# A change to a kernel

A Trainium2 kernel in raw Bass. Each change is traced through the code before it is run; then its result is given, and at the end why.

## The inputs

From the reference program:

~~~python
kernel_name = 'mk_sandwich_d1_jaxref_r8_4e9f6f'
~~~

The reference program's inputs, by name, type and shape:

~~~text
L0_attn_x: float32 [8, 256, 256]
L0_attn_w_down_q: float32 [192, 256]
L0_attn_b_down_q: float32 [192]
L0_attn_w_up_q: float32 [256, 192]
L0_attn_b_up_q: float32 [256]
L0_attn_w_down_kv: float32 [64, 256]
L0_attn_b_down_kv: float32 [64]
L0_attn_w_up_k: float32 [256, 64]
L0_attn_b_up_k: float32 [256]
L0_attn_w_up_v: float32 [256, 64]
L0_attn_b_up_v: float32 [256]
L0_attn_wq_r: float32 [256, 192]
L0_attn_bq_r: float32 [256]
L0_attn_wk_r: float32 [256, 64]
L0_attn_bk_r: float32 [256]
L0_attn_wo: float32 [256, 256]
L0_attn_bo: float32 [256]
L0_ffn_router_w: float32 [8, 256]
L0_ffn_gate_up_proj: float32 [8, 256, 1024]
L0_ffn_down_proj: float32 [8, 512, 256]
L0_ffn_shared_gate_w: float32 [256, 512]
L0_ffn_shared_up_w: float32 [256, 512]
L0_ffn_shared_down_w: float32 [512, 256]
~~~

## The kernel

This version passes the check below. Parts that the changes do not touch are left out, as marked.

~~~python
from contextlib import ExitStack
import numpy as np
import concourse.bass as bass
from concourse import mybir
F32 = mybir.dt.float32
BF16 = mybir.dt.bfloat16
I32 = mybir.dt.int32
ALU = mybir.AluOpType
ACT = mybir.ActivationFunctionType
AX = mybir.AxisListType
ds = bass.ds
P = 128
B, S, D = 8, 256, 256
NH, HD = 16, 16
DQ, DKV = 192, 64
E, I = 8, 512
NT = B * S // P
TB = S // P
KT = D // P
# ... lines 20 to 25 left out
NPART = 3
# ... lines 27 to 29 left out
K_SLOTS = (0, 0, 0, 1, 1, 2)
Q_SLOTS = (0, 1, 2, 0, 1, 0)
NSLOT = len(K_SLOTS)
ROWS = NSLOT * HD
MROWS = ROWS + NPART
HT = P // HD
WARM_ONES = 54
WLEN = KT * 2 * I + (I // P) * D
C_ID, C_TRI, C_ROPE, C_SEL = 0, 128, 256, 512
# ... lines 39 to 45 stand in the diff
    t = np.zeros((P, C_END), np.float32)
    t[:, C_ID:C_ID + P] = np.eye(P)
# ... lines 48 to 55 left out
    for top in SIDE.values():
        for f in range(ROT):
            t[top + f, C_ROPE:C_ROPE + S] = cos[:, f // 2]
# ... lines 59 to 70 stand in the diff
    x_tok = nc.dram_tensor("x_tok", [NT * P, D], F32, kind="Internal").ap()
    x_sc = nc.dram_tensor("x_sc", [NT * P, D], F32, kind="Internal").ap()
    y_exp = nc.dram_tensor("y_exp", [NR * P, D], F32, kind="Internal").ap()
    with ExitStack() as ctx:
        def sb(name, shape, dt=F32):
            return ctx.enter_context(nc.sbuf_tensor(name, shape, dt))
        def sem(name):
            return ctx.enter_context(nc.semaphore(name))
        wall = sb("wall", [P, E + 1, WLEN])
        x_sb = sb("x_sb", [P, NT, D])
        cst = sb("cst", [P, C_END])
        wd_sb = sb("wd_sb", [P, KT, D])
        wq_sb = sb("wq_sb", [P, KT, 2 * D])
        wkv_sb = sb("wkv_sb", [P, 3 * D])
        wrp_sb = sb("wrp_sb", [P, KT, P])
# ... lines 86 to 92 stand in the diff
        pv = sb("pv", [P, 4096])
        spare3 = wall[:, E - 3, :]
# ... lines 95 to 98 left out
        qf = spare[:, 0:512].rearrange("p (m c) -> p m c", m=2)
# ... lines 100 to 102 left out
        ctT = (spare[:, 2048:2560].rearrange("p (k c) -> p k c", k=KT),
# ... lines 104 to 111 left out
        parts = {"q": sb("parts_q", [P, NPART, 2, S], BF16), "k": sb("parts_k", [P, NPART, 2, S], BF16)}
        full = {"q": qf, "k": kf}
        nmax = sb("nmax", [P, 2, TB, NH // 2])
# ... lines 115 to 161 left out
        def xr(j, n=1):
            t = (spare if j < HOME else pv)[:, D * j:D * (j + n)]
# ... lines 164 to 169 stand in the diff
        cmp_h = flat_parts["k"].bitcast(F32)[:, 0:EARLY * (NT - 1)].rearrange("p (n k) -> p n k", n=EARLY)
        bank = [ctx.enter_context(nc.psum_tensor(f"bank{i}", [P, 512], F32)) for i in range(8)]
        st_bank, sm_bank, av_bank, w0, w1, w2 = bank[0:2], bank[2:4], bank[4], bank[5], bank[6], bank[7]
# ... lines 173 to 175 left out
            return (bank[6], bank[4])[n]
# ... lines 177 to 191 stand in the diff
            in_stats in_aggr in_var in_rstd at_stats at_aggr at_var at_rstd
# ... lines 193 to 197 left out
        sm = {n: sem(n) for n in names}
        def counted(value):
            return not isinstance(value, int) or value > 0
        block = ctx.enter_context(nc.Block())
        NLOAD = 3
        MOVED = {"A_R": 2, "A_T": 2, "A_Q": 3, "A_QK": 4, "M1": 4, "A_ev0": 6, "A_ev1": 6,
                 "A_khigh": 8, "A_qhigh": 8, "N_v": 9,
                 "M0": 12}
# ... lines 206 to 230 stand in the diff
            ahead = AHEAD[name.split("_")[0]]
# ... lines 232 to 242 stand in the diff
                steps[name](int(n), int(n) % 2)
        def run_slot(b, par, head, steps, order, last, behind):
# ... lines 245 to 263 left out
        def run_attention(eng, head, steps, order, last, behind=lambda *_: None):
# ... lines 265 to 271 stand in the diff
                run_slot(b, b % 2, head, steps, order, last, behind)
        def nothing(*_):
# ... lines 274 to 304 left out
        @block.sync
# ... lines 306 to 341 stand in the diff
            def xn2_store(b, par):
# ... lines 343 to 389 left out
            steps = {"A_stack": stack(0), "N_stack": stack(1), "E_store": xn2_store, "SM": nothing,
# ... lines 391 to 411 left out
        def _(pool):
            pool.memset(neg_half[:, :], -0.5).then_inc(sm["setup_pool"], 1)
            pool.memset(inv_e[:, :], float(np.exp(-1.0))).then_inc(sm["setup_pool"], 1)
            pool.wait_ge(sm["setup_pool"], 2)
            def power(name, count, out_ap, in_ap, n):
                if counted(count):
                    pool.wait_ge(sm[f"{name}_var"], count)
# ... lines 419 to 447 stand in the diff
                if counted(2 * b + half):
                    pool.wait_ge(sm["mT_ps"], 2 * b + half)
# ... lines 450 to 452 left out
                pool.tensor_tensor(res, src, mparts[:, :, 0, :], ALU.subtract).then_inc(sm["m_parts"], 1)
# ... lines 454 to 462 left out
            steps = {
# ... lines 464 to 466 left out
                "A_klow": lambda b, par: low("k", b), "A_qlow": lambda b, par: low("q", b),
# ... lines 468 to 477 stand in the diff
                     15: ("D_power2",)}
# ... lines 479 to 532 left out
            for c in (HALF - 2, HALF - 1):
# ... lines 534 to 547 stand in the diff
                                  .rearrange("p (n c) -> p n c", c=P),
                                  ones_bf[0:MROWS - ROWS, :].unsqueeze(1)
                                  .to_broadcast([MROWS - ROWS, NH * S // P, P])).then_inc(sm["ones_rows"], 16)
            def xnT_copy(b, par):
                act.wait_ge(sm["xnT_ps"], b + 1)
                act.activation(xnT, two(xnT_bank(b)), ACT.Copy).then_inc(sm["xnT_sb"], 1)
            def ct_copy(b, par):
# ... lines 555 to 557 left out
                if b == 0:
                    act.wait_ge(sm["wd_in"], 32)
                for m in range(2):
                    act.activation(ctT[par][:, m, :], two(ct_bank(b))[:, m, :], ACT.Identity, bias=bcol[:, m:m + 1]
                                   ).then_inc(sm["ct_sb"], 1)
            def qk_copy(m):
# ... lines 564 to 603 stand in the diff
                    act.wait_ge(sm["m_rows0"], 16 * (b + 1))
# ... lines 605 to 607 left out
# ... lines 608 to 614 stand in the diff
                if counted(2 * b):
# ... lines 616 to 624 left out
            def aT_copy(b, par):
# ... lines 626 to 629 left out
            def xn2T_copy(b, par):
# ... lines 631 to 633 left out
                act.activation(xn2T[:, :, :], two(router_bank(b)), ACT.Copy).then_inc(sm["xn2T_sb"], 1)
            steps = {
                "B_xnT": xnT_copy, "B_ct": ct_copy, "A_ev0": qk_copy(0), "A_ev1": qk_copy(1),
                "A_khigh": first_high, "A_qhigh": lambda b, par: high("q", b),
# ... lines 638 to 648 stand in the diff
            def xT_copy(seq, p):
                act.wait_ge(sm["xT_ps"], seq + 1)
                act.activation(xT[:, p, :], fx[:, 0:KT * P], ACT.Copy).then_inc(sm["xT_sb"], 1)
# ... lines 652 to 682 left out
        def _(dve):
# ... lines 684 to 696 stand in the diff
                    dve.memset(v_aug[:, p, :, :, HD:2 * HD], 1.0).then_inc(sm["setup_dve"], 1)
# ... lines 698 to 701 left out
                dve.sem_inc(sm["passed"], 1)
# ... lines 703 to 705 left out
            def a_stats(b, par):
# ... lines 707 to 716 left out
            def a_norm(b, par):
# ... lines 718 to 721 left out
                for t in range(TB):
                    dve.scalar_tensor_tensor(xn[:, t, :], tiles(t), mv["in"][:, t, 0:1],
                                             rstd["in"][:, t:t + 1].to_broadcast([P, D]),
                                             ALU.subtract, ALU.mult).then_inc(sm["xn_ready"], 1)
            def rope(b, par):
                dve.wait_ge(sm["r_ps"], b + 1)
                if counted(b):
# ... lines 729 to 747 stand in the diff
                    dve.wait_ge(sm["attn_w2"], 16 * 4)
                dve.wait_ge(sm["v_ps"], b + 1)
# ... lines 750 to 759 stand in the diff
                                  ALU.max, negate=True).then_inc(sm["sm_max"], 1)
            def divide(t):
                def f(b, par):
                    dve.wait_ge(sm["avT_ps"], 2 * b + t + 1)
                    o = w2[:, :].rearrange("p (h c) -> p h c", c=2 * HD)
                    dve.reciprocal(rec[:, :], o[:, :, HD]).then_inc(sm["rec_ready"], 1)
                    dve.wait_ge(sm["rec_ready"], 2 * b + t + 1)
                    if counted(b):
                        dve.wait_ge(sm["aT_ps"], b)
                    dve.tensor_tensor(a_sb[:, t, :].rearrange("p (h c) -> p h c", c=HD), o[:, :, 0:HD],
                                      rec[:, :].unsqueeze(2).to_broadcast([P, NH, HD]), ALU.mult
                                      ).then_inc(sm["a_ready"], 1)
# ... lines 772 to 794 left out
            def d_xn2(b, par):
# ... lines 796 to 801 left out
                for t in range(TB):
                    dve.scalar_tensor_tensor(xn2[:, t, :], tiles(t), mv2[:, TB * b + t, 0:1],
                                             rstd2[:, TB * b + t:TB * b + t + 1].to_broadcast([P, D]),
                                             ALU.subtract, ALU.mult).then_inc(sm["xn2_ready"], 1)
            def d_router(b, par):
                dve.wait_ge(sm["rt_ps"], b + 1)
                dve.tensor_copy(logits[:, ds(TB * b, TB), :],
# ... lines 809 to 816 stand in the diff
                     6: ("D_div0",), 8: ("D_div1", "B_norm",), 9: ("N_v",), 11: ("D_y",),
# ... lines 818 to 900 left out
            def way_back(n, par):
                chain(dve.scalar_tensor_tensor(base[:, :], base[:, :], float(P), low[:, :], ALU.mult, ALU.add))
# ... lines 903 to 910 stand in the diff
                dve.tensor_scalar(xr(j)[:, 0, :], x_sb[:, j, :], mv2[:, j, 0:1], gain[:, j:j + 1],
                                  ALU.subtract, ALU.mult).then_inc(sm["xr_ready"], 1)
# ... lines 913 to 957 left out
                dve.sem_inc(sm["passed"], 1)
# ... lines 959 to 961 left out
                dve.sem_inc(sm["passed"], 1)
# ... lines 963 to 971 left out
        def _(pe):
            ident = cst[:, C_ID:C_ID + P]
            def products(out_ap, pairs):
                for n, (lhsT, rhs) in enumerate(pairs):
                    last = pe.matmul(out_ap, lhsT, rhs, start=(n == 0), stop=(n == len(pairs) - 1))
                return last
            def turn(out_ap, in_ap):
                return pe.transpose(out_ap, in_ap, ident)
            def warm_bf(b, par):
# ... lines 981 to 999 stand in the diff
                        last = turn(two(xnT_bank(b))[:, k, P * t:P * t + P], xn[:, t, P * k:P * k + P])
                last.then_inc(sm["xnT_ps"], 1)
            def a_ct(b, par):
                if b == 0:
                    pe.wait_ge(sm["wd_in"], 32)
# ... lines 1005 to 1016 left out
            def a_rope(b, par):
                if b == 0:
                    pe.wait_ge(sm["attn_w"], 16 * NLOAD)
                if b == 1 or b == 2:
                    pe.wait_ge(sm["k_sb"], 2 * b)
                pe.wait_ge(sm["ct_sb"], 2 * b + 2)
                products(w0[:, 0:S], [(wrp_sb[:, k, :], ctT[par][:, k, :]) for k in range(KT)]
# ... lines 1024 to 1033 stand in the diff
                              start=(m == 0), stop=False, skip_group_check=True)
            def a_qk(b, par):
                pe.wait_ge(sm["rope_sb"], b + 1)
                qr, kr = slice(0, DKV), slice(DKV, P)
# ... lines 1038 to 1042 left out
                pe.matmul(two(w1)[:, 0, :], cst[qr, C_SEL:C_SEL + P], rope_t[qr, :],
# ... lines 1044 to 1070 stand in the diff
                    if b == B - 1:
                        pe.wait_ge(sm["k_sb"], 2 * B)
# ... lines 1073 to 1083 left out
            def quad(b, par, g):
                pe.wait_ge(sm["exp_done"], NH * b + QUAD * g + QUAD)
                if g % 2 == 0:
                    if counted(2 * b + g // 2):
# ... lines 1088 to 1093 stand in the diff
                                         v_aug[:, par, k, QUAD * g + c, :],
                                         probs[g % 2][:, c, S * k:S * k + S],
                                         start=(k == 0), stop=(k == TB - 1))
                last.then_inc(sm["av_done"], 1)
# ... lines 1098 to 1103 stand in the diff
                    pe.wait_ge(sm["m_rows1"], 16 * (b + 1))
                if counted(NH * b + h - 1):
# ... lines 1106 to 1113 stand in the diff
                    return
# ... lines 1115 to 1119 left out
                def f(b, par):
                    if t == 0:
                        pe.wait_ge(sm["o_copied"], 2 * b + 2)
                        if b == B - 2:
                            pe.wait_ge(sm["mT_sb"], 2 * B - 1)
                        elif b == B - 1:
                            pe.wait_ge(sm["y_ready"], b)
                        elif b >= 1:
                            pe.wait_ge(sm["logits_sb"], b)
                        else:
                            pe.wait_ge(sm["mT_sb"], 4)
                    else:
                        pe.wait_ge(sm["a_ready"], 2 * b + 1)
                    for g in range(4):
                        last = turn(w2[:, P * g:P * g + P], o_sb[:, g, P * t:P * t + P])
                    last.then_inc(sm["avT_ps"], 1)
# ... lines 1136 to 1163 left out
            def d_router(b, par):
                pe.wait_ge(sm["xn2T_sb"], b + 1)
                for t in range(TB):
# ... lines 1167 to 1173 stand in the diff
                     "M1": lambda b, par: m_turn(b, par, 1), "D_avT0": av_turn(0), "D_avT1": av_turn(1),
# ... lines 1175 to 1223 left out
            def gate_and_up(seq, p, kind):
                w, _ = gate_up_of(kind, seq)
# ... lines 1226 to 1237 left out
                def f(s, p):
                    if k == 0:
                        pe.wait_ge(sm["w_in"], 16 * (2 * (E - LATE) + 3))
                        pe.wait_ge(sm["xT_sb"], s + 1)
                        pe.wait_ge(sm["sm_max"], NH * B)
                    last = pe.matmul((fg, fu)[r][:, :], xT[:, p, P * k:P * k + P],
                                     wall[:, E, 2 * I * k + I * r:2 * I * k + I * r + I],
                                     start=(k == 0), stop=(k == KT - 1))
                    if k == KT - 1:
                        last.then_inc(sm[("g_ps", "u_ps")[r]], 1)
                return f
            def shared_half(r):
                def f(s, p):
                    pe.wait_ge(sm["xT_sb"], s + 1)
                    pe.wait_ge(sm[("sg_sb", "h_sb")[r]], s)
                    products((fg, fu)[r][:, :], [(xT[:, p, P * k:P * k + P],
                                                  wall[:, E, 2 * I * k + I * r:2 * I * k + I * r + I])
                                                 for k in range(KT)]).then_inc(sm[("g_ps", "u_ps")[r]], 1)
# ... lines 1256 to 1284 left out
            def body(seq, n, p, kinds):
# ... lines 1286 to 1291 left out
                _, w = gate_up_of(kind, seq)
# ... lines 1293 to 1301 left out
def kernel(**inputs):
# ... lines 1303 to 1318 left out
    wkv = np.concatenate([padded(head_minor(g["L0_attn_w_up_k"].T), P - DKV),
                          padded(head_minor(unturned(wk_r)), P - DKV),
                          padded(g["L0_attn_w_up_v"].T, P - DKV)], 1)
# ... lines 1322 to 1332 stand in the diff
        "x": g["L0_attn_x"].reshape(B * S, D),
# ... lines 1334 to 1355 left out
~~~

## The check

Each version is built for the chip and then run in the instruction-level simulator with its race detector on. The run must end, and the outputs must be finite and agree with the reference within bounds. A version can fail by a data race, a semaphore race, a deadlock, NaN or inf, wrong values, a read of memory that it has not written, or a refusal by the build. The simulator fills memory that was never written with NaN and refuses most reads of bytes that still belong to an earlier tile.

## Change 1, to the kernel above

~~~diff
--- before.py
+++ after.py
@@ -39,7 +39,8 @@
 C_DESC, C_TILE, C_LE, C_LT, C_ROW, C_NUM = 640, 648, 664, 728, 792, 793
 ROT = 10
 SIDE = {"q": 0, "k": DKV}
-C_END = C_NUM + P
+C_EVEN, C_ODD, C_SELH = C_NUM + P, C_NUM + P + 1, C_NUM + P + 2
+C_END = C_SELH + P
 def head_minor(a):
     return np.moveaxis(a.reshape(*a.shape[:-1], -1, HT, HD), -1, -2).reshape(a.shape)
 def constants():
@@ -59,12 +60,15 @@
             t[top + ROT + f, C_ROPE:C_ROPE + S] = sin[:, f // 2] * (1 if f % 2 else -1)
             for r in (f, ROT + f):
                 t[top + r, C_SEL + HT * f] = 1.0
+                t[top + r, C_SELH + f] = 1.0
     t[:, C_DESC:C_DESC + E] = E - np.arange(E)
     t[:, C_TILE:C_TILE + NT] = P * np.arange(NT)
     t[:, C_LE:C_LE + E * E] = (np.arange(E)[None, :] <= np.arange(E)[:, None]).reshape(-1)
     t[:, C_LT:C_LT + E * E] = (np.arange(E)[None, :] < np.arange(E)[:, None]).reshape(-1)
     t[:, C_ROW] = np.arange(P)
     t[:, C_NUM:C_NUM + P] = np.arange(P)
+    t[:, C_EVEN] = np.arange(P) // HD % 2 == 0
+    t[:, C_ODD] = np.arange(P) // HD % 2 == 1
     return t
 def program(nc, x, const, w_down, w_q, w_kv, w_rope, w_out, w_router, bias_col, bias_v, bias_o,
             gate_up, down, sh_gate, sh_up, sh_down, out):
@@ -86,7 +90,7 @@
         rope_t = sb("rope_t", [P, S])
         wo_sb = sb("wo_sb", [P, KT, D])
         wr_sb = sb("wr_sb", [P, KT, E])
-        bcol = sb("bcol", [P, 12])
+        bcol = sb("bcol", [P, 20])
         bv_sb = sb("bv_sb", [P, D])
         bo_sb = sb("bo_sb", [P, D])
         stacks = sb("stacks", [P, 2, 2, NH, S], BF16)
@@ -164,6 +168,14 @@
             return t.rearrange("p (n c) -> p n c", n=n)
         lows = [wq_sb[:, k, D * c:D * (c + 1)].bitcast(BF16).rearrange("p (n r) -> p n r", n=4)
                 for k in range(KT) for c in range(2)]
+        early = wall[:, E - 4, :]
+        qh, kh_even, kh_odd = (early[:, 512 * n:512 * n + 512].rearrange("p (m c) -> p m c", m=2) for n in range(3))
+        parts_1 = {k: early[:, 1536 + 768 * n:2304 + 768 * n].bitcast(BF16).rearrange("p (a m c) -> p a m c", a=NPART, m=2)
+                   for n, k in enumerate("qk")}
+        wq_h = wall[:, E - 5, 0:512].rearrange("p (k c) -> p k c", k=KT)
+        wk_h = wall[:, E - 5, 512:768]
+        def parts_of(k, b):
+            return parts_1[k] if b == 1 else parts[k]
         flat_parts = {k: parts[k][:, :, :, :].rearrange("p a b c -> p (a b c)") for k in "qk"}
         in_tile = flat_parts["q"][:, 0:NT * NR].rearrange("p (n t) -> p n t", n=NT)
         in_tile2 = flat_parts["q"][:, NT * NR:3 * NT * NR].rearrange("p (n a t) -> p n a t", n=NT, a=2)
@@ -177,15 +189,22 @@
         def two(t):
             return t[:, :].rearrange("p (a c) -> p a c", a=2)
         def xnT_bank(b):
-            return {1: st_bank[0], 2: av_bank}.get(b, w0)
+            return av_bank if b == 1 else w0
         def ct_bank(b):
-            return st_bank[1] if b == 1 else w1
+            return w2 if b == 1 else w1
+        def v_bank(b):
+            return st_bank[1] if b == 0 else w1
+        def first_bank(u):
+            return (sm_bank[0], sm_bank[1], av_bank)[u % 3]
+        def first_head(u):
+            half, n = u // 8, u % 8
+            return half, 2 * (n % 4) + n // 4
         def m_bank(b, half):
             return w0 if (b, half) == (B - 1, 1) else w2
         def router_bank(b):
             return w1 if b in (B - 3, B - 2) else w2
         names = """passed x0_in x1_in x2_in x_in wd_in attn_w attn_w2 const_in ones_rows
-            xn_ready xnT_ps xnT_sb ct_ps ct_sb r_ps rope_sb qk_ps k_sb q_sb v_ps v_ready kh qh k_res q_res km qm kl ql stacked0 stacked1
+            ident_in hw_sb hqk_ps hq_sb hk_sb xn_ready xnT_ps xnT_sb ct_ps ct_sb r_ps rope_sb qk_ps k_sb q_sb v_ps v_ready kh qh k_res q_res km qm kl ql stacked0 stacked1
             sm_ps sm_max m_parts mT_ps mT_sb m_rows0 m_rows1 st_ready exp_done av_done o_copied
             avT_ps rec_ready a_ready aT_ps aT_sb wo_ps y_ready yn_ready x1_ready xn2_ready xn2_out
             xn2T_ps xn2T_sb rt_ps logits_sb setup_pool setup_dve bias_sum id_ready
@@ -206,25 +225,31 @@
         AHEAD = {"B": 3, "A": 2, "N": 1, "M0": 1, "M1": 0, "C": 0, "D": -1, "E": -2}
         PROLOGUE = ((0, "O_rows W_ones B_stats B_power B_norm B_xnT"),
                     (1, "B_stats B_power B_norm"),
-                    (0, "B_ct A_ones A_R A_T A_Q A_QK"),
+                    (0, "A_ones B_ct"),
                     (1, "B_xnT"),
-                    (0, "A_ev0 F0_khigh F0_qhigh F0_kres F0_qres A_ev1 F0_kmid F0_qmid F0_klow F0_qlow"),
+                    (0, "H_w A_R A_T A_Q A_QK H_Q H_QK A_ev0 A_ev1 A_khigh A_qhigh H_q0 H_k0 A_kres A_kmid"),
                     (1, "B_ct"),
-                    (0, "F0_stack A_stack N_v W_stacks"),
-                    (2, "B_stats B_power B_norm"),
-                    (0, "F1_khigh F1_qhigh F1_kres S0 S1 F1_qres"),
-                    (1, "A_R A_T"),
-                    (0, "F1_kmid F1_qmid F1_klow"),
-                    (1, "A_Q"),
-                    (0, "S2 S3 F1_qlow N_stack"),
+                    (0, "A_qres A_qmid H_q1 A_klow A_qlow A_stack S0 S1 S2"),
+                    (1, "A_R"),
+                    (0, "S3"),
+                    (1, "A_T A_Q"),
+                    (0, "S4 H_k1 S5"),
                     (1, "A_QK"),
-                    (2, "B_xnT"),
-                    (0, "S4 S5 S6 S7 W_max M0 W_rows"),
-                    (1, "A_ev0 F0_khigh F0_qhigh F0_kres F0_qres A_ev1 F0_kmid F0_qmid F0_klow F0_qlow"),
-                    (1, "A_stack F1_khigh F1_qhigh F1_kres F1_qres"))
-        FIRST_ROW = {0: ((1, "F1_kmid F1_qmid F1_klow F1_qlow"), (2, "B_ct B_ct1"))}
-        def split_of(b, m=1):
-            return 2 * b + m + 1 if b < 2 else b + 3
+                    (0, "S6 S7 N_v S8 S9"),
+                    (1, "A_ev0 A_ev1"),
+                    (0, "S10 M0 S11"),
+                    (2, "B_stats B_power"),
+                    (1, "A_khigh A_qhigh A_kres A_qres A_kmid A_qmid A_klow A_qlow A_stack"),
+                    (0, "S12 S13"),
+                    (2, "B_norm B_xnT"),
+                    (0, "S14 S15"))
+        FIRST_ROW = {0: ((2, "B_ct B_ct1"),)}
+        def place(h):
+            return 2 * (h % HT) + h // HT
+        def half_of(t, m):
+            return t.rearrange("p (h m) c -> p h m c", m=2)[:, :, m, :]
+        def stacked_of(m, b):
+            return ("stacked0", b + 1) if m == 0 or b < 2 else ("stacked1", b - 1)
         def exists(b):
             return not isinstance(b, int) or 0 <= b < B
         def step_of(steps, name, b, par):
@@ -232,11 +257,11 @@
             if exists(b + ahead):
                 steps[name](b + ahead, (par + ahead) % 2)
         def units(b, h):
-            if not (isinstance(b, int) and b == 0):
+            if b:
                 return ((1, h),)
-            if h < 4:
-                return (0, 2 * h + 8), (0, 2 * h + 9)
-            return ((1, h - 4),) if h < 12 else ((1, 2 * h - 16), (1, 2 * h - 15))
+            if h < 6:
+                return ()
+            return ((1, 2 * h - 12), (1, 2 * h - 11)) if h < 12 else ((1, h),)
         def play(steps, text):
             for word in text.split():
                 name, n = word.split(":")
@@ -265,7 +290,7 @@
             for n, names in PROLOGUE:
                 for name in names.split():
                     if name[0] == "S":
-                        steps["SM"](0, 0, int(name[1]))
+                        steps["SM"](0, 0, int(name[1:]))
                     elif name in steps:
                         steps[name](n, n % 2)
             for b in range(B):
@@ -306,36 +331,42 @@
         def _(sp):
             x_t = x.rearrange("(n p) d -> p n d", p=P)
             sp.dma_start(x_sb[:, 0:TB, :], x_t[:, 0:TB, :]).then_inc(sm["x0_in"], 16)
-            sp.dma_start(cst[:, :], const).then_inc(sm["const_in"], 16)
-            sp.dma_start(wd_sb[:, :, :], w_down.rearrange("(k p) n -> p k n", p=P)).then_inc(sm["wd_in"], 16)
-            sp.dma_start(bcol[:, :], bias_col).then_inc(sm["wd_in"], 16)
+            sp.dma_start(cst[:, C_ID:C_ID + P], const[:, C_ID:C_ID + P]).then_inc(sm["ident_in"], 16)
             sp.dma_start(x_sb[:, TB:2 * TB, :], x_t[:, TB:2 * TB, :]).then_inc(sm["x1_in"], 16)
-            sp.dma_start(wkv_sb[:, :], w_kv).then_inc(sm["attn_w"], 16)
-            sp.dma_start(wrp_sb[:, :, :], w_rope.rearrange("(k p) n -> p k n", p=P)).then_inc(sm["attn_w"], 16)
-            sp.dma_start(wq_sb[:, :, :], w_q.rearrange("(k p) n -> p k n", p=P)).then_inc(sm["attn_w"], 16)
+            sp.dma_start(cst[:, C_ID + P:C_END], const[:, C_ID + P:C_END]).then_inc(sm["const_in"], 16)
             sp.dma_start(x_sb[:, 2 * TB:3 * TB, :], x_t[:, 2 * TB:3 * TB, :]).then_inc(sm["x2_in"], 16)
             sp.dma_start(bv_sb[:, :], bias_v.partition_broadcast(P)[:, 0, :]).then_inc(sm["attn_w2"], 16)
             sp.dma_start(bo_sb[:, :], bias_o.partition_broadcast(P)[:, 0, :]).then_inc(sm["attn_w2"], 16)
             sp.dma_start(wo_sb[:, :, :], w_out.rearrange("(k p) n -> p k n", p=P)).then_inc(sm["attn_w2"], 16)
             sp.dma_start(wr_sb[:, :, :], w_router.rearrange("(k p) n -> p k n", p=P)).then_inc(sm["attn_w2"], 16)
             sp.dma_start(x_sb[:, 3 * TB:NT, :], x_t[:, 3 * TB:NT, :]).then_inc(sm["x_in"], 16)
+            def whole(b):
+                for part in range(NPART):
+                    for side, key, slots, sems in ((1, "k", K_SLOTS, ("kh", "km", "kl")),
+                                                   (0, "q", Q_SLOTS, ("qh", "qm", "ql"))):
+                        sp.wait_ge(sm[sems[part]], b + 1)
+                        for r, slot in enumerate(slots):
+                            if slot == part:
+                                sp.dma_start(
+                                    stacks[HD * r:HD * r + HD, b, side, :, :].rearrange("d h c -> d (h c)"),
+                                    parts_of(key, b)[:, part, :, :],
+                                ).then_inc(sm["stacked0"], 16)
             def stack(m):
                 def f(b, par):
-                    before = NH * (b - 2) + 8 * (m + 1)
-                    if counted(before):
-                        sp.wait_ge(sm["st_ready"], before)
-                        sp.sem_inc(sm["passed"], 1)
-                    first = b == 0 and m == 0
+                    if b < 2:
+                        if m == 0:
+                            whole(b)
+                        return
+                    sp.wait_ge(sm["st_ready"], NH * (b - 2) + 8 * (m + 1))
+                    sp.sem_inc(sm["passed"], 1)
                     for side, key, slots, sems in ((1, "k", K_SLOTS, ("kh", "km", "kl")),
                                                    (0, "q", Q_SLOTS, ("qh", "qm", "ql"))):
                         for part in range(NPART):
-                            if first and key == "q" and part < 2:
-                                continue
-                            sp.wait_ge(sm[sems[part]], split_of(b, m))
+                            sp.wait_ge(sm[sems[part]], b + 1)
                             for r, slot in enumerate(slots):
                                 if slot == part:
                                     sp.dma_start(
-                                        stacks[HD * r:HD * r + HD, par, side, 8 * m:8 * m + 8, :],
+                                        half_of(stacks[HD * r:HD * r + HD, b % 2, side, :, :], m),
                                         parts[key][:, part, m, :],
                                     ).then_inc(sm[f"stacked{m}"], 16)
                 return f
@@ -419,29 +450,13 @@
                 pool.tensor_tensor(out_ap, in_ap, neg_half[:, 0:1].to_broadcast([P, n]), ALU.pow
                                    ).then_inc(sm[f"{name}_rstd"], 1)
             def residual(k, b):
-                pool.wait_ge(sm[f"{k}h"], split_of(b))
-                pool.tensor_tensor(full[k], full[k], parts[k][:, 0, :, :], ALU.subtract
+                pool.wait_ge(sm[f"{k}h"], b + 1)
+                pool.tensor_tensor(full[k], full[k], parts_of(k, b)[:, 0, :, :], ALU.subtract
                                    ).then_inc(sm[f"{k}_res"], 1)
             def low(k, b):
-                pool.wait_ge(sm[f"{k}m"], split_of(b))
-                pool.tensor_tensor(parts[k][:, 2, :, :], full[k], parts[k][:, 1, :, :], ALU.subtract
+                pool.wait_ge(sm[f"{k}m"], b + 1)
+                pool.tensor_tensor(parts_of(k, b)[:, 2, :, :], full[k], parts_of(k, b)[:, 1, :, :], ALU.subtract
                                    ).then_inc(sm[f"{k}l"], 1)
-            def half_residual(k, m):
-                def f(b, par):
-                    if k == "q" and b == 0:
-                        return
-                    pool.wait_ge(sm[f"{k}h"], split_of(b, m))
-                    pool.tensor_tensor(full[k][:, m, :], full[k][:, m, :], parts[k][:, 0, m, :], ALU.subtract
-                                       ).then_inc(sm[f"{k}_res"], 1)
-                return f
-            def half_low(k, m):
-                def f(b, par):
-                    if k == "q" and b == 0:
-                        return
-                    pool.wait_ge(sm[f"{k}m"], split_of(b, m))
-                    pool.tensor_tensor(parts[k][:, 2, m, :], full[k][:, m, :], parts[k][:, 1, m, :], ALU.subtract
-                                       ).then_inc(sm[f"{k}l"], 1)
-                return f
             def m_split(b, par, half):
                 n = 8 * b + 4 * half
                 pool.wait_ge(sm["sm_max"], NH * b + 8 * (half + 1))
@@ -468,10 +483,6 @@
                 "D_power": lambda b, par: power("at", b + 1, rstd["at"][:, :], var["at"][:, :], TB),
                 "D_x1": add_x,
                 "D_power2": lambda b, par: power("ff", b + 1, rstd2[:, ds(TB * b, TB)], var["ff"][:, :], TB),
-                "F0_kres": half_residual("k", 0), "F0_qres": half_residual("q", 0),
-                "F1_kres": half_residual("k", 1), "F1_qres": half_residual("q", 1),
-                "F0_klow": half_low("k", 0), "F0_qlow": half_low("q", 0),
-                "F1_klow": half_low("k", 1), "F1_qlow": half_low("q", 1),
                 "SM": nothing}
             order = {0: ("M1",), 6: ("B_power",), 8: ("A_kres", "M0",),
                      9: ("A_qres",), 10: ("A_klow",), 11: ("A_qlow",), 12: ("D_power",), 13: ("D_x1",),
@@ -534,14 +545,29 @@
                 plus_x(c, c % 2)
         @block.scalar
         def _(act):
-            def first_stack(b, par):
-                for part, name in ((0, "qh"), (1, "qm")):
-                    act.wait_ge(sm[name], 1)
-                    for r, slot in enumerate(Q_SLOTS):
-                        if slot == part:
-                            act.dma_start(stacks[HD * r:HD * r + HD, 0, 0, 0:8, :], parts["q"][:, part, 0, :]
-                                          ).then_inc(sm["stacked0"], 16)
+            def first_loads():
+                act.dma_start(wd_sb[:, :, :], w_down.rearrange("(k p) n -> p k n", p=P)).then_inc(sm["wd_in"], 16)
+                act.dma_start(bcol[:, :], bias_col).then_inc(sm["wd_in"], 16)
+                act.dma_start(wrp_sb[:, :, :], w_rope.rearrange("(k p) n -> p k n", p=P)).then_inc(sm["attn_w"], 16)
+                act.dma_start(wq_sb[:, :, :], w_q.rearrange("(k p) n -> p k n", p=P)).then_inc(sm["attn_w"], 16)
+                act.dma_start(wkv_sb[:, :], w_kv).then_inc(sm["attn_w"], 16)
+            def first_w(b, par):
+                act.wait_ge(sm["bias_sum"], 2)
+                for k in range(KT):
+                    act.activation(wq_h[:, k, :].rearrange("p (m h d) -> p m h d", m=2, h=HT),
+                                   wq_sb[:, k, 0:D].rearrange("p (m d h) -> p m h d", m=2, h=HT), ACT.Copy
+                                   ).then_inc(sm["hw_sb"], 1)
+                act.activation(wk_h.rearrange("p (m h d) -> p m h d", m=2, h=HT),
+                               wkv_sb[:, 0:D].rearrange("p (m d h) -> p m h d", m=2, h=HT), ACT.Copy
+                               ).then_inc(sm["hw_sb"], 1)
+            def first_q(m):
+                def f(b, par):
+                    act.wait_ge(sm["hqk_ps"], 1)
+                    act.activation(qh[:, m, :], two(st_bank[1])[:, m, :], ACT.Identity, bias=bcol[:, 12 + m:13 + m]
+                                   ).then_inc(sm["hq_sb"], 1)
+                return f
             def ones_rows(b, par):
+                first_loads()
                 act.wait_ge(sm["setup_dve"], 1)
                 for p in range(2):
                     act.dma_start(stacks[ROWS:MROWS, p, 1, :, :].rearrange("p h c -> p (h c)")
@@ -564,40 +590,30 @@
                 def f(b, par):
                     if m == 0:
                         if b == 0:
-                            act.wait_ge(sm["bias_sum"], 1)
+                            act.wait_ge(sm["bias_sum"], 2)
                         act.wait_ge(sm["qk_ps"], b + 1)
                         if counted(b):
-                            act.wait_ge(sm["kl"], split_of(b - 1))
-                            act.wait_ge(sm["ql"], split_of(b - 1))
+                            act.wait_ge(sm["kl"], b)
+                            act.wait_ge(sm["ql"], b)
                     act.activation(kf[:, m, :], two(w0)[:, m, :], ACT.Identity, bias=bcol[:, 4 + m:5 + m]
                                    ).then_inc(sm["k_sb"], 1)
                     act.activation(qf[:, m, :], two(w1)[:, m, :], ACT.Identity, bias=bcol[:, 2 + m:3 + m]
                                    ).then_inc(sm["q_sb"], 1)
                 return f
             def first_high(b, par):
-                if counted(16 * 2 * NSLOT * b):
-                    act.wait_ge(sm["stacked0"], 16 * 2 * NSLOT * b)
-                if counted(16 * 2 * NSLOT * b):
-                    act.wait_ge(sm["stacked1"], 16 * 2 * NSLOT * b)
+                if b == 2:
+                    act.wait_ge(sm["stacked0"], 16 * 2 * NSLOT)
+                elif b > 2:
+                    for m in range(2):
+                        name, count = stacked_of(m, b - 1)
+                        act.wait_ge(sm[name], 16 * 2 * NSLOT * count)
                 high("k", b)
             def high(k, b):
                 act.wait_ge(sm[f"{k}_sb"], 2 * b + 2)
-                act.activation(parts[k][:, 0, :, :], full[k], ACT.Copy).then_inc(sm[f"{k}h"], 1)
+                act.activation(parts_of(k, b)[:, 0, :, :], full[k], ACT.Copy).then_inc(sm[f"{k}h"], 1)
             def mid(k, b):
-                act.wait_ge(sm[f"{k}_res"], split_of(b))
-                act.activation(parts[k][:, 1, :, :], full[k], ACT.Copy).then_inc(sm[f"{k}m"], 1)
-            def half_high(k, m):
-                def f(b, par):
-                    act.wait_ge(sm[f"{k}_sb"], 2 * b + m + 1)
-                    if b == 1:
-                        act.wait_ge(sm[f"stacked{m}"], 16 * 2 * NSLOT)
-                    act.activation(parts[k][:, 0, m, :], full[k][:, m, :], ACT.Copy).then_inc(sm[f"{k}h"], 1)
-                return f
-            def half_mid(k, m):
-                def f(b, par):
-                    act.wait_ge(sm[f"{k}_res"], split_of(b, m))
-                    act.activation(parts[k][:, 1, m, :], full[k][:, m, :], ACT.Copy).then_inc(sm[f"{k}m"], 1)
-                return f
+                act.wait_ge(sm[f"{k}_res"], b + 1)
+                act.activation(parts_of(k, b)[:, 1, :, :], full[k], ACT.Copy).then_inc(sm[f"{k}m"], 1)
             def mT_out(b, par, half):
                 act.wait_ge(sm["mT_ps"], 2 * b + half + 1)
                 if half:
@@ -608,7 +624,7 @@
                 act.activation(mT[:, :], m_bank(b, half)[:, 0:P].bitcast(BF16)[0:NPART * NH // 2, :], ACT.Copy
                                ).then_inc(sm["mT_sb"], 1)
                 act.wait_ge(sm["mT_sb"], 2 * b + half + 1)
-                act.dma_start(stacks[ROWS:MROWS, par, 0, 8 * half:8 * half + 8, :],
+                act.dma_start(half_of(stacks[ROWS:MROWS, par, 0, :, :], half),
                               mT[:, :]).then_inc(sm[f"m_rows{half}"], 16)
             def o_copy(b, half):
                 act.wait_ge(sm["av_done"], NQ * b + 2 * half + 2)
@@ -638,11 +654,8 @@
                 "A_kmid": lambda b, par: mid("k", b), "A_qmid": lambda b, par: mid("q", b),
                 "M0": lambda b, par: mT_out(b, par, 0), "M1": lambda b, par: mT_out(b, par, 1),
                 "C_o0": lambda b, par: o_copy(b, 0), "D_o1": lambda b, par: o_copy(b, 1),
-                "D_aT": aT_copy, "E_xn2T": xn2T_copy, "SM": nothing, "O_rows": ones_rows, "F0_stack": first_stack,
-                "F0_khigh": half_high("k", 0), "F0_qhigh": half_high("q", 0),
-                "F1_khigh": half_high("k", 1), "F1_qhigh": half_high("q", 1),
-                "F0_kmid": half_mid("k", 0), "F0_qmid": half_mid("q", 0),
-                "F1_kmid": half_mid("k", 1), "F1_qmid": half_mid("q", 1)}
+                "D_aT": aT_copy, "E_xn2T": xn2T_copy, "SM": nothing, "O_rows": ones_rows,
+                "H_w": first_w, "H_q0": first_q(0), "H_q1": first_q(1)}
             order = {2: ("M1",), 3: ("E_xn2T",), 4: ("D_o1",),
                      5: ("A_ev0",), 6: ("A_ev1",), 7: ("A_khigh",), 8: ("A_qhigh",), 9: ("D_aT", "A_kmid",), 10: ("B_xnT", "A_qmid",),
                      12: ("C_o0",), 13: ("M0",), 14: ("B_ct",)}
@@ -684,13 +697,17 @@
             def ones_and_sums(b, par):
                 dve.wait_ge(sm["attn_w"], 16 * NLOAD)
                 dve.wait_ge(sm["wd_in"], 32)
+                dve.wait_ge(sm["ident_in"], 16)
                 dve.wait_ge(sm["const_in"], 16)
                 dve.tensor_copy(idb[:, :], cst[:, C_ID:C_ID + P]).then_inc(sm["setup_dve"], 1)
                 dve.tensor_copy(tri_bf[:, :], cst[:, C_TRI:C_TRI + P]).then_inc(sm["setup_dve"], 1)
                 dve.tensor_tensor(wkv_sb[:, 0:D], wkv_sb[:, 0:D], wkv_sb[:, D:2 * D], ALU.add)
                 dve.tensor_tensor(wq_sb[:, :, 0:D], wq_sb[:, :, 0:D], wq_sb[:, :, D:2 * D], ALU.add)
+                dve.tensor_tensor(bcol[:, 12:16], bcol[:, 12:16], bcol[:, 16:20], ALU.add
+                                  ).then_inc(sm["bias_sum"], 1)
                 dve.tensor_tensor(bcol[:, 2:6], bcol[:, 2:6], bcol[:, 6:10], ALU.add
                                   ).then_inc(sm["bias_sum"], 1)
+                dve.wait_ge(sm["bias_sum"], 2)
             def ones(b, par):
                 dve.memset(ones_bf[:, :], 1.0).then_inc(sm["setup_dve"], 1)
                 for p in range(2):
@@ -729,19 +746,13 @@
                     dve.wait_ge(sm["qk_ps"], b)
                 dve.scalar_tensor_tensor(rope_t[:, :], w0[:, 0:S], bcol[:, 10:11], cst[:, C_ROPE:C_ROPE + S],
                                          ALU.add, ALU.mult).then_inc(sm["rope_sb"], 1)
-            def first_residual(m):
+            def first_k(m):
                 def f(b, par):
-                    if b == 0:
-                        dve.wait_ge(sm["qh"], split_of(b, m))
-                        dve.tensor_tensor(qf[:, m, :], qf[:, m, :], parts["q"][:, 0, m, :], ALU.subtract
-                                          ).then_inc(sm["q_res"], 1)
-                return f
-            def first_low(m):
-                def f(b, par):
-                    if b == 0:
-                        dve.wait_ge(sm["qm"], split_of(b, m))
-                        dve.tensor_tensor(parts["q"][:, 2, m, :], qf[:, m, :], parts["q"][:, 1, m, :], ALU.subtract
-                                          ).then_inc(sm["ql"], 1)
+                    dve.wait_ge(sm["hqk_ps"], 1)
+                    for dst, col in ((kh_even, C_EVEN), (kh_odd, C_ODD)):
+                        dve.scalar_tensor_tensor(dst[:, m, :], two(st_bank[0])[:, m, :], bcol[:, 14 + m:15 + m],
+                                                 cst[:, col:col + 1].to_broadcast([P, S]), ALU.add, ALU.mult
+                                                 ).then_inc(sm["hk_sb"], 1)
                 return f
             def v_add(b, par):
                 if isinstance(b, int) and b == 0:
@@ -750,10 +761,16 @@
                 if b >= 2:
                     dve.wait_ge(sm["av_done"], NQ * (b - 1))
                 dve.tensor_tensor(v_aug[:, par, :, :, 0:HD],
-                                  two(w1).rearrange("p t (h d) -> p t h d", d=HD),
+                                  two(v_bank(b)).rearrange("p t (h d) -> p t h d", d=HD),
                                   bv_sb[:, :].rearrange("p (h d) -> p h d", d=HD).unsqueeze(1)
                                   .to_broadcast([P, TB, NH, HD]), ALU.add).then_inc(sm["v_ready"], 1)
             def sm_max(b, par, u):
+                if b == 0:
+                    half, h = first_head(u)
+                    dve.wait_ge(sm["sm_ps"], u + 1)
+                    dve.tensor_reduce(nmax[:, half, :, h], two(first_bank(u)), AX.X, ALU.max, negate=True
+                                      ).then_inc(sm["sm_max"], 1)
+                    return
                 half, qt, pair = u // 8, (u // 4) % 2, u % 4
                 dve.wait_ge(sm["sm_ps"], NH * b + u + 1)
                 dve.tensor_reduce(nmax[:, half, qt, 2 * pair:2 * pair + 2], two(sm_bank[u % 2]), AX.X,
@@ -809,8 +826,7 @@
                                 router_bank(b)[:, 0:TB * E].rearrange("p (t e) -> p t e", e=E)).then_inc(sm["logits_sb"], 1)
             steps = {
                 "O_rows": ones, "A_ones": ones_and_sums, "A_T": rope,
-                "F0_qres": first_residual(0), "F1_qres": first_residual(1),
-                "F0_qlow": first_low(0), "F1_qlow": first_low(1), "B_stats": a_stats, "B_norm": a_norm, "N_v": v_add, "SM": sm_max,
+                "H_k0": first_k(0), "H_k1": first_k(1), "B_stats": a_stats, "B_norm": a_norm, "N_v": v_add, "SM": sm_max,
                 "D_div0": divide(0), "D_div1": divide(1), "D_y": d_wo, "D_yn": d_yn, "D_stats": d_stats,
                 "E_xn2": d_xn2, "E_router": d_router}
             order = {0: ("E_xn2",), 1: ("A_T",), 5: ("E_router", "B_stats",),
@@ -903,8 +919,8 @@
                 dve.tensor_copy(back_i[:, :], base[:, :]).then_inc(sm["back_ready"], 1)
             def scaled(j, par):
                 if j == 0:
-                    dve.wait_ge(sm["kl"], split_of(B - 1))
-                    dve.wait_ge(sm["ql"], split_of(B - 1))
+                    dve.wait_ge(sm["kl"], B)
+                    dve.wait_ge(sm["ql"], B)
                     dve.wait_ge(sm["v_ps"], B)
                 if j == HOME:
                     dve.wait_ge(sm["av_done"], NQ * B)
@@ -981,19 +997,11 @@
                 pe.wait_ge(sm["setup_dve"], 1)
                 for _ in range(WARM_ONES):
                     pe.matmul(w2[:, 0:P], ones_bf[:, :], ones_bf[:, :], start=True, stop=True)
-            def warm(n, to):
-                def f(b, par):
-                    if to is av_bank:
-                        pe.wait_ge(sm["xnT_sb"], 3)
-                    for _ in range(n):
-                        pe.matmul(to[:, :], ident, x_sb[:, 0:TB, :].rearrange("p t c -> p (t c)"),
-                                  start=True, stop=True)
-                return f
             def a_xnT(b, par):
                 if isinstance(b, int) and b == 0:
-                    pe.wait_ge(sm["const_in"], 16)
+                    pe.wait_ge(sm["ident_in"], 16)
                 pe.wait_ge(sm["xn_ready"], TB * (b + 1))
-                if b >= 3:
+                if b >= 2:
                     pe.wait_ge(sm["k_sb"], 2 * b)
                 for k in range(KT):
                     for t in range(TB):
@@ -1024,10 +1032,8 @@
                          ).then_inc(sm["r_ps"], 1)
             def a_q(b, par):
                 if b == 0:
-                    pe.wait_ge(sm["bias_sum"], 1)
-                if b == 1:
-                    pe.wait_ge(sm["v_ready"], 1)
-                if b == 2:
+                    pe.wait_ge(sm["bias_sum"], 2)
+                if b == 1 or b == 2:
                     pe.wait_ge(sm["q_sb"], 2 * b)
                 for m in range(2):
                     pe.matmul(two(w1)[:, m, :], wq_sb[:, 0, P * m:P * m + P], ctT[par][:, 0, :],
@@ -1044,27 +1050,63 @@
                           start=False, stop=True, skip_group_check=True)
                 pe.matmul(two(w0)[:, 0, :], cst[kr, C_SEL:C_SEL + P], rope_t[kr, :],
                           start=False, stop=True, skip_group_check=True).then_inc(sm["qk_ps"], 1)
+            def first_qk_a(b, par):
+                pe.wait_ge(sm["hw_sb"], 3)
+                for m in range(2):
+                    pe.matmul(two(st_bank[1])[:, m, :], wq_h[:, 0, P * m:P * m + P], ctT[par][:, 0, :],
+                              start=(m == 0), stop=False, skip_group_check=True)
+            def first_qk_b(b, par):
+                qr, kr = slice(0, DKV), slice(DKV, P)
+                for m in range(2):
+                    pe.matmul(two(st_bank[1])[:, m, :], wq_h[qr, 1, P * m:P * m + P], ctT[par][qr, 1, :],
+                              start=False, stop=(m == 1), skip_group_check=True)
+                    pe.matmul(two(st_bank[0])[:, m, :], wk_h[kr, P * m:P * m + P], ctT[par][kr, 1, :],
+                              start=(m == 0), stop=(m == 1), skip_group_check=True)
+                pe.matmul(two(st_bank[1])[:, 0, :], cst[qr, C_SELH:C_SELH + P], rope_t[qr, :],
+                          start=False, stop=True, skip_group_check=True)
+                pe.matmul(two(st_bank[0])[:, 0, :], cst[kr, C_SELH:C_SELH + P], rope_t[kr, :],
+                          start=False, stop=True, skip_group_check=True).then_inc(sm["hqk_ps"], 1)
             def a_v(b, par):
-                before = 1 if b == 0 else min(b + 2, B)
-                pe.wait_ge(sm["q_sb"], 2 * before)
+                if b == 0:
+                    pe.wait_ge(sm["hq_sb"], 2)
+                else:
+                    pe.wait_ge(sm["q_sb"], 2 * min(b + 2, B))
                 for t in range(TB):
-                    last = products(two(w1)[:, t, :], [(ctT[par][:, 1, P * t:P * t + P], wkv_sb[:, 2 * D:3 * D])])
+                    last = products(two(v_bank(b))[:, t, :], [(ctT[par][:, 1, P * t:P * t + P], wkv_sb[:, 2 * D:3 * D])])
                 last.then_inc(sm["v_ps"], 1)
+            def first_scores(u):
+                half, h = first_head(u)
+                rows = slice(32 * (h // 2), 32 * (h // 2) + 32)
+                if u == 2:
+                    pe.wait_ge(sm["xnT_sb"], 2)
+                if u % 8 == 0:
+                    pe.wait_ge(sm["hq_sb"], half + 1)
+                if u % 4 == 0:
+                    pe.wait_ge(sm["hk_sb"], 2 * half + h % 2 + 1)
+                if u >= 3:
+                    pe.wait_ge(sm["sm_max"], u - 2)
+                for t in range(TB):
+                    last = pe.matmul(two(first_bank(u))[:, t, :], qh[rows, half, P * t:P * t + P],
+                                     (kh_even, kh_odd)[h % 2][rows, half, :], start=True, stop=True)
+                last.then_inc(sm["sm_ps"], 1)
             def sm_scores(b, par, u):
+                if b == 0:
+                    return first_scores(u)
                 half, qt, pair = u // 8, (u // 4) % 2, u % 4
                 if u % 8 == 0:
-                    pe.wait_ge(sm[f"stacked{half}"], 16 * 2 * NSLOT * (b + 1))
-                if counted(NH * b + u - 1):
-                    pe.wait_ge(sm["sm_max"], NH * b + u - 1)
+                    name, count = stacked_of(half, b)
+                    pe.wait_ge(sm[name], 16 * 2 * NSLOT * count)
+                pe.wait_ge(sm["sm_max"], NH if (b, u) == (1, 0) else NH * b + u - 1)
                 for c in range(2):
                     h = 8 * half + 2 * pair + c
                     last = pe.matmul(two(sm_bank[u % 2])[:, c, :],
-                                     stacks[0:ROWS, par, 0, h, P * qt:P * qt + P],
-                                     stacks[0:ROWS, par, 1, h, :], start=True, stop=True)
+                                     stacks[0:ROWS, par, 0, place(h), P * qt:P * qt + P],
+                                     stacks[0:ROWS, par, 1, place(h), :], start=True, stop=True)
                 last.then_inc(sm["sm_ps"], 1)
             def m_turn(b, par, half):
                 if isinstance(b, int) and b == 0 and half == 0:
                     pe.wait_ge(sm["setup_dve"], 5)
+                    pe.wait_ge(sm["ct_sb"], 4)
                 pe.wait_ge(sm["m_parts"], 8 * b + 4 * half + 4)
                 if half:
                     pe.wait_ge(sm["mT_sb"], 2 * b + 1)
@@ -1088,6 +1130,8 @@
                         pe.wait_ge(sm["o_copied"], 2 * b + g // 2)
                 if g == 0:
                     pe.wait_ge(sm["v_ready"], b + 1)
+                    if b == 0:
+                        pe.wait_ge(sm["sm_max"], NH - 1)
                 for k in range(TB):
                     for c in range(QUAD):
                         last = pe.matmul(two(av_bank)[32 * c:32 * c + 32, g % 2, :],
@@ -1098,6 +1142,10 @@
             def head(b, par, h):
                 if h == 0 and isinstance(b, int) and b < 2:
                     pe.wait_ge(sm["ones_rows"], 32)
+                if b == 0 and h < 2:
+                    pe.wait_ge(*((sm["hk_sb"], 4), (sm["v_ready"], 1))[h])
+                if b == 0 and h == 0:
+                    pe.wait_ge(sm["stacked0"], 16 * 2 * NSLOT)
                 if h == 0:
                     pe.wait_ge(sm["m_rows0"], 16 * (b + 1))
                 if h == 8:
@@ -1106,8 +1154,8 @@
                     pe.wait_ge(sm["exp_done"], NH * b + h - 1)
                 for k in range(TB):
                     last = pe.matmul(two(st_bank[h % 2])[:, k, :],
-                                     stacks[0:MROWS, par, 1, h, P * k:P * k + P],
-                                     stacks[0:MROWS, par, 0, h, :], start=True, stop=True)
+                                     stacks[0:MROWS, par, 1, place(h), P * k:P * k + P],
+                                     stacks[0:MROWS, par, 0, place(h), :], start=True, stop=True)
                 last.then_inc(sm["st_ready"], 1)
             def behind(b, par, h):
                 if h % QUAD < QUAD - 1:
@@ -1167,7 +1215,7 @@
                     last = products(router_bank(b)[:, E * t:E * t + E], [(xn2T[:, k, P * t:P * t + P], wr_sb[:, k, :])
                                                              for k in range(KT)])
                 last.then_inc(sm["rt_ps"], 1)
-            steps = {"W_ones": warm_bf, "W_stacks": warm(7, w2), "W_max": warm(2, w2), "W_rows": warm(3, av_bank),
+            steps = {"W_ones": warm_bf, "H_Q": first_qk_a, "H_QK": first_qk_b,
                      "B_xnT": a_xnT, "B_ct": a_ct, "B_ct1": lambda b, par: ct_half(b, 1), "A_R": a_rope, "A_Q": a_q,
                      "A_QK": a_qk, "N_v": a_v,
                      "SM": sm_scores, "M0": lambda b, par: m_turn(b, par, 0),
@@ -1322,11 +1370,12 @@
     wrp = np.zeros((D, P), f)
     wrp[0:DQ, SIDE["q"]:SIDE["q"] + 2 * ROT] = turned(wq_r)
     wrp[DQ:D, SIDE["k"]:SIDE["k"] + 2 * ROT] = turned(wk_r)
-    col = np.zeros((P, 12), f)
+    col = np.zeros((P, 20), f)
     col[:, 0:2] = np.concatenate([g["L0_attn_b_down_q"], g["L0_attn_b_down_kv"]]).reshape(2, P).T
     for c, v in ((2, g["L0_attn_b_up_q"]), (4, g["L0_attn_b_up_k"]),
                  (6, unturned(g["L0_attn_bq_r"])), (8, unturned(g["L0_attn_bk_r"]))):
         col[:, c:c + 2] = head_minor(v).reshape(2, P).T
+        col[:, c + 10:c + 12] = np.asarray(v, f).reshape(2, P).T
     col[SIDE["q"]:SIDE["q"] + 2 * ROT, 10] = turned(g["L0_attn_bq_r"])
     col[SIDE["k"]:SIDE["k"] + 2 * ROT, 10] = turned(g["L0_attn_bk_r"])
     arrays = {
~~~

### Trace

1. Hunks in order:
 - Constants: `C_EVEN`, `C_ODD`, `C_SELH` are added and `C_END` grows by 130.
 - Tiles: `bcol` goes to 20 columns. `early` (wall slot E-4) holds `qh`, `kh_even`, `kh_odd`, `parts_1`; slot E-5 holds `wq_h`, `wk_h`.
 - Banks: `xnT_bank(1)`=av_bank, `ct_bank(1)`=w2, `v_bank(0)`=st_bank[1], and `first_bank` rotates over sm_bank[0], sm_bank[1], av_bank.
 - Semaphores added: `ident_in hw_sb hqk_ps hq_sb hk_sb`.
 - Schedule: new `PROLOGUE`, `FIRST_ROW`, `units`, `place`, `half_of`, `stacked_of`.
 - SP: loads reordered; `whole(b)` stacks b=0 and b=1 on `stacked0`; later halves keep two semaphores.
 - Pool: half splits removed, counts become b+1.
 - ACT: `first_loads`, `first_w`, `first_q`, new `first_high`; half splits removed.
 - DVE: two bias sums, `first_k`, batch-0 `sm_max`.
 - PE: warm-ups removed; `first_qk_a/b`, `first_scores`, changed waits.
 - Host: `col` gets columns 12 to 19.

2. Do the sizes fit? `WLEN` = 2·2·512 + 4·256 = 3072. `early` uses 3·512 = 1536, then two pieces of 768, ending at 3072. Each piece is 1536 bf16 = 3·2·256. `wq_h` and `wk_h` take 768 columns. New SBUF is 130 + 8 floats, 552 bytes per partition. Exact.

3. Host bias: c+10 for c=2,4,6,8 gives columns 12, 14, 16, 18. The sum `bcol[:, 12:16] + bcol[:, 16:20]` pairs q with q and k with k. Columns 10 and 11 are untouched. `head_minor` maps (m h d) to (m d h), so the unpermuted vector is head-major, matching `wq_h`.

4. Stack layout. Destination "d (h c)" for 16 rows has 16·4096 = 65536 elements; the source is 128·2·256 = 65536. Source partition p = 8d + hh, then m, then c, gives column block 2·hh + m. `place(h)` = 2·(h % 8) + h // 8 agrees. `half_of(..., m)` picks blocks 2·hh + m for b≥2 and for the max rows. Consistent.

5. Batch-0 scores. `first_head`: u=0..3 gives heads 0, 2, 4, 6; u=4..7 gives 1, 3, 5, 7. Rows 32·(h//2) hold two heads and the masked key removes the other. `hk_sb` waits at u=0, 4, 8, 12 are 1, 2, 3, 4; `first_k` adds two per m. `hq_sb` waits are 1 and 2. Unit u≥3 waits `sm_max` ≥ u-2, which is unit u-3 reduced, the last user of its bank. Adjacent units use different row tiles but different banks, so the row-tile collision is avoided.

6. Accumulation in `first_qk_a/b`: for each st bank the m=0 matmul has start=True, m=1 finds clear bits and overwrites, and the SELH matmul adds to half 0. The Trainium skill's PSUM page says a matmul without the first flag overwrites where the bit is clear. Sums are right.

7. Is `rope_t` overwritten under `first_qk_b`? `rope(1)` waits only `qk_ps` ≥ 1, which precedes H_QK. But DVE plays H_k0 earlier, with `dve.wait_ge(sm["hqk_ps"], 1)`. That closes it.

8. Banks.
 - u=2 into av_bank waits `xnT_sb` ≥ 2.
 - M0 into w2 waits `ct_sb` ≥ 4.
 - v(0) into st_bank[1] waits `hq_sb` ≥ 2.
 - Head 0 into st_bank[0] waits `hk_sb` ≥ 4, and head 1 waits `v_ready` ≥ 1.
 - `quad` g=0 waits `sm_max` ≥ 15, covering u=14, the last av_bank unit.
 - a_q(1) waits `q_sb` ≥ 2 and xnT(2) waits `k_sb` ≥ 4.

9. Constants and start-up. ACT issues `first_loads` before its wait on `setup_dve`; DVE's `ones` provides that count without needing the loads, so no cycle. The transpose waits `ident_in`, and DVE waits both loads before reading `cst`. `bias_sum` reaches 2 and every printed waiter asks for 2.

10. `full` reuse: A_ev0(1) waits `kl` ≥ 1 and `ql` ≥ 1, after Pool's low for b=0. Pool then waits `kh` ≥ 2 for b=1. Counts are one per batch. When expert loads enter wall slots E-4 and E-5 is in lines left out, so that stays open.

11. Now `stacked0`. `whole(0)` issues 2 sides × 6 slots = 12 DMAs, 12·16 = 192. `whole(1)` issues 12 more on the same semaphore, total 384. Two waits ask for the middle value: `pe.wait_ge(sm["stacked0"], 16 * 2 * NSLOT)` in head(0, 0) and the b==2 branch of `first_high`. Must `whole(0)` have landed before `whole(1)` issues?

12. SP's only gates in `whole(1)` are `sp.wait_ge(sm[sems[part]], b + 1)`, so `kh` ≥ 2 first. `kh` reaches 2 after ACT's high("k", 1), which needs `k_sb` ≥ 4. A_ev0(1) needs `qk_ps` ≥ 2, `kl` ≥ 1, `ql` ≥ 1. `first_high(1)` has no stacked wait: neither b == 2 nor b > 2. The removed `half_high` had `if b == 1: act.wait_ge(sm[f"stacked{m}"], 16 * 2 * NSLOT)`, which formerly held back the second batch.

13. Does another engine supply the order? PE plays A_QK(1) before any stacked wait, since batch-0 scores use `qh` and `kh_*` and not `stacks`. Head(0, 0) comes after S15. ACT's M0 waits only the max chain and its own copy (`mT_sb`). Pool reads `parts`, not `stacks`. SP waits on no `stacked0` value. No printed line orders the last DMA of `whole(0)` before the first of `whole(1)`.

14. Does the shared SP queue order them? The DMA page of the Trainium skill says completion is not FIFO per issuing engine, and that two DMAs in flight sharing one semaphore can let an early wait pass on the later one's increments. So `stacked0` ≥ 192 can be met by, say, 11 DMAs of `whole(0)` and one of `whole(1)`. Head(0, 0) could then read an unlanded row. The 384 wait of sm_scores(1) and the later totals of 192·(b+1) cover all increments and are sound.

15. Weighing: arithmetic, layout, banks and liveness close. The fault is the wait for 192 on `stacked0`, met by increments from two unordered batches, at head(0, 0). It follows from the missing order and does not depend on actual delay. The resulting stale read is the same fault's consequence. Remaining doubts are the unseen expert loads and how strictly the check treats one queue. The forecast is a semaphore race.

Verdict before the run: it fails with a semaphore race (chance of passing: 27 in 100).

### Result

The version failed with a semaphore race.

~~~text
SemaphoreRace: PE (I-3270) waits for semaphore $135 stacked0 >= 192, which can be met by SP (I-63) (incremented it to 16), SP (I-64) (incremented it to 32), SP (I-65) (incremented it to 48), SP (I-67) (incremented it to 64), SP (I-68) (incremented it to 80), SP (I-69) (incremented it to 96), SP (I-71) (incremented it to 112), SP (I-72) (incremented it to 128), SP (I-74) (incremented it to 144), SP (I-75) (incremented it to 160), SP (I-77) (incremented it to 176), SP (I-79) (incremented it to 192) and also by SP (I-71) (incremented it to 112), SP (I-72) (incremented it to 128), SP (I-74) (incremented it to 144), SP (I-75) (incremented it to 160), SP (I-77) (incremented it to 176), SP (I-79) (incremented it to 192), SP (I-81) (incremented it to 208), SP (I-82) (incremented it to 224), SP (I-83) (incremented it to 240), SP (I-85) (incremented it to 256), SP (I-86) (incremented it to 272), S
~~~

## Trying a fix

Steps 11 to 14 found this fault. I-3270 is the wait in head(0, 0), and 192 is `16 * 2 * NSLOT`. The counts up to 192 are `whole(0)`; those from 208 (I-81) are `whole(1)`, unordered after them. One SP wait orders them.

~~~diff
--- before.py
+++ after.py
@@ -342,4 +342,7 @@
             sp.dma_start(x_sb[:, 3 * TB:NT, :], x_t[:, 3 * TB:NT, :]).then_inc(sm["x_in"], 16)
             def whole(b):
+                if b == 1:
+                    sp.wait_ge(sm["stacked0"], 16 * 2 * NSLOT)
+                    sp.sem_inc(sm["passed"], 1)
                 for part in range(NPART):
                     for side, key, slots, sems in ((1, "k", K_SLOTS, ("kh", "km", "kl")),
~~~

SP now issues the second batch only after all 12 transfers of the first have counted to 192, so both waits for 192 are exact. `whole(0)` needs nothing that `whole(1)` produces, so no cycle appears. Batch 2 increments follow `st_ready` of 8, which PE likely raises after its 384 wait. No total moves except `passed`, which no printed line awaits. The unseen expert loads into slots E-4 and E-5 remain the main doubt. Chance of passing: 74 in 100.

The patched version passed the check.

The run confirms that the added `sp.wait_ge(sm["stacked0"], 16 * 2 * NSLOT)` ends the race; the patched version was not run on a chip. It cures the fault and keeps the whole change, but gives up the overlap of the two batches, since SP waits for the landing of `whole(0)`. The same wait could stand in `first_high(1)`, as in the removed `half_high`. The pass is also the only evidence on the expert loads. The `passed` increment was not tested alone.

## Why change 1 failed

A wait for at least a count is safe from an increment that is ordered after the wait or after the increments it counted. The Trainium skill's DMA page gives the ground: completion is not FIFO per issuing engine. Before the change, `half_high` held batch 1 back with `if b == 1: act.wait_ge(sm[f"stacked{m}"], 16 * 2 * NSLOT)`. A chip could be harmed: that page reports stale data on trn2 from such sharing.

The trace in hindsight. The forecast of a semaphore race was right, and steps 11 to 14 decided it. The wall layout of 3072 columns and the 552 added bytes recount correctly. Step 1 says too much with "warm-ups removed": `W_stacks`, `W_max` and `W_rows` go, but `W_ones` with `warm_bf` stays. Step 7 is false in one word: `rope(1)` does not wait only for `qk_ps` ≥ 1, since `dve.wait_ge(sm["r_ps"], b + 1)` also asks for `r_ps` ≥ 2, which PE raises in A_R(1), after H_QK; its conclusion stands. Step 10 left the expert loads into the wall slots open; they rest on left-out lines, and the patched version passes with the same buffers. Step 13 partly rests on left-out lines of `mT_out`. The doubt in step 15 about one queue is settled: issue from one engine does not order one DMA's landing after another's, neither across DMA engines nor for a write after an earlier write in one ring.

To carry over. When a change puts two batches of DMAs on one semaphore and still waits for the first batch's total, find what orders the second batch's increments after that wait, or after the first batch's increments. A wait for the first total before the second batch is issued is one way. If a removed block held that order, a shared issuing queue does not replace it.
